# A change to a kernel

A Trainium2 kernel in raw Bass. Each change is traced through the code before it is run; then its result is given, and at the end why.

## The inputs

From the reference program:

~~~python
kernel_name = 'mk_perceiver_d1_seqx_r8_b17c1d'
~~~

The reference program's inputs, by name, type and shape:

~~~text
x: float32 [2, 128, 128]
ctx_1024: float32 [2, 2048, 128]
L0_xattn_Wq: float32 [128, 128]
L0_xattn_bq: float32 [128]
L0_xattn_Wk: float32 [128, 128]
L0_xattn_bk: float32 [128]
L0_xattn_Wv: float32 [128, 128]
L0_xattn_bv: float32 [128]
L0_xattn_Wo: float32 [128, 128]
L0_xattn_bo: float32 [128]
L0_attn_qkv_w: float32 [384, 128]
L0_attn_proj_w: float32 [128, 128]
L0_attn_proj_b: float32 [128]
L0_attn_slopes: float32 [16]
L0_ffn_keys: float32 [16, 128]
L0_ffn_w1: float32 [16, 512, 128]
L0_ffn_b1: float32 [16, 512]
L0_ffn_w2: float32 [16, 128, 512]
L0_ffn_b2: float32 [16, 128]
L0_ffn_rw: float32 [16, 128]
L0_ffn_rb: float32 [16]
~~~

## The kernel

This version passes the check below. Parts that the changes do not touch are left out, as marked.

~~~python
import numpy as np
import concourse.bass as bass
from concourse import mybir
from contextlib import ExitStack
B, S, D, H = 2, 128, 128, 16
DK = D // H
CTX = 2048
E, F, TOP = 16, 512, 4
FC = F // 128
NK = CTX // 128
PAIRS = H // 2
GH = 4
NG = H // GH
HALF = 64
M_ROWS = 3
TERM0 = 16
TERMS = [(0, 0), (0, 1), (0, 2), (1, 0), (1, 1), (2, 0)]
STACKS = [(0, 0, 2), (0, 2, PAIRS), (1, 0, PAIRS)]
K_RUNS = [(0, 3), (3, 2), (5, 1)]
SCALE = DK ** -0.5
LN_EPS = 1e-5
CLIP = 1e-12
MAX_BIAS = 8.0
MINUS_ONES2 = 0xBF80BF80 - (1 << 32)
def build(nc, x, ctxT, wq, wk, wv, wo, bqk, bv, bo, qkvw, projw, projb, slopes,
          keysT, w1, b1, w2, b2, rwT, rb, ident_in, blocks_in, rot_in, dist_in, tri_in, quart_in, sumrow_in, sel3_in, out):
    fp32, bf16, i32 = mybir.dt.float32, mybir.dt.bfloat16, mybir.dt.int32
    ALU, ACT, AX = mybir.AluOpType, mybir.ActivationFunctionType, mybir.AxisListType
    with ExitStack() as es:
        def sb(name, shape, dt=fp32):
            return es.enter_context(nc.sbuf_tensor(name, shape, dt))
        def sem(name):
            return es.enter_context(nc.semaphore(name))
        ident = sb("ident", [128, 128])
        identb = sb("identb", [128, 128], bf16)
        blocks = sb("blocks", [128, H])
        blocksb = sb("blocksb", [128, H], bf16)
        rot = sb("rot", [128, 2, DK])
        dist = sb("dist", [128, 128])
        tri = sb("tri", [128, E, E])
        quart = sb("quart", [128, GH])
        sumrow = sb("sumrow", [128, GH])
        xs = sb("xs", [128, B, D])
        cT = sb("cT", [128, B, CTX])
        wqs, wks, wvs, wos = (sb(n, [128, 128]) for n in ("wqs", "wks", "wvs", "wos"))
        qkvs = sb("qkvs", [128, 3 * D])
        projs = sb("projs", [128, D])
        cols = sb("cols", [128, 2])
        bvB, boB, pbB, slB = (sb(n, [128, w]) for n, w in (("bvB", D), ("boB", D), ("pbB", D), ("slB", H)))
        w1s = sb("w1s", [128, E * F])
        b1s = sb("b1s", [128, E * FC])
        b2s = sb("b2s", [E, D])
        keys_s, rw_s = sb("keys_s", [128, E]), sb("rw_s", [128, E])
        rb_s = sb("rb_s", [1, E])
        kst = sb("kst", [128, B, PAIRS, CTX], bf16)
        alibi = sb("alibi", [128, H, 128])
        kr = sb("kr", [128, 2, 1024])
        kmx = sb("kmx", [128, B * H])
        vau = sb("vau", [128, B * NK, H, DK + 1])
        qst = sb("qst", [128, PAIRS, 2, B * S], bf16)
        qf = sb("qf", [128, B * S])
        qr = sb("qr", [128, B * S])
        qp = sb("qp", [128, len(TERMS), B * S], bf16)
        NE = 4
        ex = sb("ex", [128, NE, 512])
        mx2 = sb("mx2", [128, B, H, 4])
        mx = sb("mx", [128, B, H])
        mxr = sb("mxr", [128, GH])
        mpad = sb("mpad", [128, 2, GH // 2, 128], bf16)
        oS = sb("oS", [128, B, 512])
        zero = sb("zero", [128, 8])
        expo = sb("expo", [128, 64])
        st = sb("st", [128, B, 6])
        mv = sb("mv", [128, B, 2])
        rstd = sb("rstd", [128, B])
        xn = sb("xn", [128, B, D])
        xT = sb("xT", [128, B * S])
        rec = sb("rec", [128, B, H])
        cn = sb("cn", [128, B, D])
        cnT = sb("cnT", [128, B * S])
        qsq = sb("qsq", [128, B * S])
        blbk = sb("blbk", [128, H])
        kmaxc = sb("kmaxc", [B * H, 1])
        kbc = sb("kbc", [B * H, 128])
        count = sb("count", [128, B])
        fk = sb("fk", [128, 2, 128], bf16)
        fq = sb("fq", [128, 2, 2, 128], bf16)
        fv = sb("fv", [128, GH, DK + 1])
        fo = sb("fo", [128, 128])
        facc = sb("facc", [128, 128])
        sm = sb("sm", [128, B, H])
        sl8 = sb("sl8", [128, H])
        qT = sb("qT", [128, B, 128])
        kq = sb("kq", [128, B, GH, 128])
        rope0 = sb("rope0", [128, 3, 2 * D])
        neg = sb("neg", [128, 128])
        gk = sb("gk", [128, E])
        ksq2 = sb("ksq2", [128, E])
        lg = sb("lg", [128, B, E])
        lmx = sb("lmx", [128, B])
        x2s = sb("x2s", [128, B])
        rk = sb("rk", [128, B, E])
        wr = sb("wr", [128, B, E])
        wsum = sb("wsum", [128, B])
        wT = sb("wT", [E, B * S])
        sel3 = sb("sel3", [3 * E, E])
        sel3b = sb("sel3b", [3 * E, E], bf16)
        wr3 = sb("wr3", [128, B, 3, E], bf16)
        wrr = sb("wrr", [128, B, E])
        w3T = sb("w3T", [3 * E, B * S], bf16)
        nrm = sb("nrm", [128, B, H])
        qbk = sb("qbk", [128, B, H])
        sumq = sb("sumq", [128, B, H])
        low = sb("low", [128, B, H])
        onec = sb("onec", [128, 128])
        flag = sb("flag", [1, B], i32)
        parts_d = nc.dram_tensor("parts_d", [B, 2, 3, DK * PAIRS, CTX], bf16).ap()
        qparts_d = nc.dram_tensor("qparts_d", [2, len(TERMS), DK * PAIRS, B * S], bf16).ap()
        kflat = kst[:].rearrange("p b r k -> p (b r k)").bitcast(fp32)
        w2s = kflat[:, 0:E * FC * D].rearrange("p (n d) -> p n d", d=D)
        sc = [v.rearrange("p (h k) -> p h k", h=H) for v in (cT[:, 1, :], kflat[:, 12288:14336])]
        pT = [cT[:, b, :].rearrange("p (h k) -> p h k", h=H) for b in range(B)]
        cflat = cT[:].rearrange("p b k -> p (b k)")
        rope = [rope0[:], kflat[:, 8192:8192 + 6 * D].rearrange("p (t n) -> p t n", t=3)]
        rankw = [kflat[:, 10240 + 512 * n:10752 + 512 * n].rearrange("p (b e f) -> p b e f", b=B, e=E) for n in range(2)]
        yT = kflat[:, 12288:12544]
        fe, fC = kr[:, 0, 0:512], kr[:, 0, 512:1024]
        kp = w1s[:, 0:6144].bitcast(bf16).rearrange("p (n t k) -> p n t k", n=2 * B, t=3)
        ksq = ex[:].rearrange("p n k -> p (n k)").bitcast(bf16).rearrange("p (n k) -> p n k", n=2 * NG)
        hid = [cflat[:, 1024 * i:1024 * (i + 1)].rearrange("p (f t) -> p f t", f=FC) for i in range(4)]
        ps = es.enter_context(nc.psum_tensor("ps", [128, 8, 512], fp32))
        d_x, d_w, d_wq, d_wv, d_q, d_wt, d_w2, d_out, d_const, d_bl, d_bv = (sem("d_" + n) for n in (
            "x", "w", "wq", "wv", "q", "wt", "w2", "out", "const", "bl", "bv"))
        d_c0 = sem("d_c00")
        d_c = [sem(f"d_c{n}") for n in range(2 * B)]
        d_kb = [sem(f"d_kb{n}") for n in range(len(STACKS))]
        d_kd = [sem(f"d_kd{n}") for n in range(2 * B)]
        d_qd = sem("d_qd")
        d_fg, d_fc, d_fs = ([sem(f"d_{n}{b}") for b in range(B)] for n in ("fg", "fc", "fs"))
        f_C, f_Cc, f_sc, f_ex, f_max, f_pv, f_add, f_end, f_clr = ([sem(f"s_f_{n}{b}") for b in range(B)] for n in (
            "C", "Cc", "sc", "ex", "max", "pv", "add", "end", "clr"))
        s = {n: sem("s_" + n) for n in (
            "dve", "pool", "init", "rstd", "xn", "xT", "xTc", "q", "qf", "qparts", "kproj", "k0", "kr", "kparts",
            "ksq", "kn", "kmx", "v", "vau", "unitA", "redA", "mpad", "mT", "mrow", "scB", "exp", "pv", "blk", "kmxT",
            "ones", "v2", "zb", "va", "selb", "nrm", "lowa", "okc", "tab", "qkv", "rope", "qkT", "qkTc", "s2", "sc2",
            "ex2", "pT", "pTd", "pTa", "pv2", "lgt", "rex", "wts", "wTp", "wTc", "up", "gelu", "wb", "mul", "down",
            "yc", "yt", "oS", "oT", "bnd", "bndq", "cnt", "flag", "cn", "cnT", "cnTc", "o", "x1")}
        block = es.enter_context(nc.Block())
        def ring_jobs():
            out = []
            for u in range(8 * B * NG):
                out.append(("unit", u))
                if u % 8 == 0 and u:
                    out.append(("turn", u // 8 - 1))
            out.append(("turn", B * NG - 1))
            return out
        JOBS = ring_jobs()
        SLOT = {job: i % 2 for i, job in enumerate(JOBS)}
        BEFORE = {job: JOBS[i - 2] for i, job in enumerate(JOBS) if i >= 2}
        N_UNITS = 8 * B * NG
        TILES = B * NG * NK // 2
        def unit_of(u):
            g = u // 8
            return g // NG, 2 * (g % NG) + (u % 8) // 4, u % 4
        N_CONST = 17
        LEAD = 2
        AHEAD = 4
        TAIL = [2, 7]
        kst_v = kst[:].rearrange("p b r k -> p (b r) k")
        vau_v = vau[:].rearrange("p c h d -> p (c h) d")
        oS_v = oS[:].rearrange("p b n -> p (b n)")
        CHECK = TILES - 8 - LEAD
        def bad_rows(eng, b):
            eng.wait_ge(s["flag"], b + 1)
            return eng.value_load(flag[0:1, b:b + 1], min_val=0, max_val=128)
        def clip_moves(sp, b):
            with sp.If(bad_rows(sp, b)):
                with sp.Fori(0, NG) as n:
                    for r in range(2):
                        sp.dma_start(fq[:, r], qst[:, bass.ds(2 * n + r, 1), :, b * S:(b + 1) * S]
                                     .rearrange("p r a n -> p (r a) n")).then_inc(d_fg[b], 16)
                    sp.dma_start(fo[:], oS[:, b, bass.ds(128 * n, 128)]).then_inc(d_fg[b], 16)
                    with sp.Fori(0, NK) as c:
                        it = n * NK + c
                        sp.wait_ge(f_pv[b], it + 1)
                        sp.dma_start(fk[:], kst[:, b, bass.ds(2 * n, 2), bass.ds(128 * c, 128)]).then_inc(d_fc[b], 16)
                        sp.dma_start(fv[:], vau_v[:, bass.ds(c * H + n * GH + b * NK * H, GH), :]).then_inc(d_fc[b], 16)
                    sp.wait_ge(f_add[b], (n + 1) * NK)
                    sp.dma_start(oS[:, b, bass.ds(128 * n, 128)], facc[:]).then_inc(d_fs[b], 16)
                sp.wait_ge(d_fs[b], NG * 16)
                sp.wait_ge(f_end[b], 1)
        @block.sync
        def _(sp):
            sp.dma_start(wks[:], wk).then_inc(d_w, 16)
            sp.dma_start(cT[:, 0, 0:512], ctxT[0, :, 0:512]).then_inc(d_c0, 16)
            sp.dma_start(cT[:, 0, 512:1024], ctxT[0, :, 512:1024]).then_inc(d_c[0], 16)
            sp.dma_start(xs[:], x.rearrange("b s d -> s b d")).then_inc(d_x, 16)
            sp.dma_start(cols[:, 0:2], bqk).then_inc(d_w, 16)
            sp.dma_start(ident[:], ident_in).then_inc(d_x, 16)
            sp.dma_start(wqs[:], wq).then_inc(d_wq, 16)
            sp.dma_start(cT[:, 0, 1024:CTX], ctxT[0, :, 1024:CTX]).then_inc(d_c[1], 16)
            sp.dma_start(cT[:, 1, 0:1024], ctxT[1, :, 0:1024]).then_inc(d_c[2], 16)
            sp.dma_start(wvs[:], wv).then_inc(d_wv, 16)
            sp.dma_start(cT[:, 1, 1024:CTX], ctxT[1, :, 1024:CTX]).then_inc(d_c[3], 16)
            def parts_out(n):
                b, k0 = n // 2, 1024 * (n % 2)
                sp.wait_ge(s["kparts"], n + 1)
                for a in range(2):
                    sp.dma_start(parts_d[b, a, :, :, k0:k0 + 1024].rearrange("t r n -> r t n"), kp[HALF * a:HALF * a + HALF, n])\
                        .then_inc(d_kd[n], 16)
            def stack(i, parities=(0, 1)):
                b, p0, p1 = STACKS[i]
                sp.wait_ge(s["ones"], 2 * (b + 1))
                sp.wait_ge(d_kd[2 * b], 32)
                sp.wait_ge(d_kd[2 * b + 1], 32)
                for a in parities:
                    for t0, m in K_RUNS:
                        r0 = HALF * a + TERM0 + DK * t0
                        src = parts_d[b, a, 0:m].rearrange("t (d p) n -> (t d) p n", d=DK)
                        sp.dma_start(kst[r0:r0 + DK * m, b, p0:p1, :], src[:, p0:p1, :]).then_inc(d_kb[i], 16)
            parts_out(0)
            parts_out(1)
            sp.wait_ge(s["qparts"], 1)
            for a in range(2):
                sp.dma_start(qparts_d[a].rearrange("t r n -> r t n"), qp[HALF * a:HALF * a + HALF]).then_inc(d_qd, 16)
            stack(0, [0])
            sp.wait_ge(s["init"], 1)
            sp.wait_ge(d_qd, 32)
            for a in range(2):
                r0 = HALF * a + TERM0
                sp.dma_start(qst[r0:HALF * a + HALF, :, a, :],
                             qparts_d[a].rearrange("t (d p) n -> (t d) p n", d=DK)).then_inc(d_q, 16)
            stack(0, [1])
            stack(1)
            parts_out(2)
            parts_out(3)
            stack(2)
            for n in range(2 * B):
                sp.wait_ge(d_kd[n], 32)
            for n in range(4):
                sp.dma_start(w1s[:, n * E * F // 4:(n + 1) * E * F // 4], w1[:, n * E * F // 4:(n + 1) * E * F // 4])\
                    .then_inc(d_wt, 16)
            clip_moves(sp, 0)
            sp.wait_ge(s["scB"], NG * NK)
            for n in range(4):
                sp.dma_start(w2s[:, 16 * n:16 * n + 16, :], w2[:, 16 * n:16 * n + 16, :]).then_inc(d_w2, 16)
            clip_moves(sp, 1)
            sp.wait_ge(s["x1"], 1)
            sp.dma_start(out.rearrange("b s d -> s b d"), xs[:]).then_inc(d_out, 16)
            sp.wait_ge(d_out, 16)
        @block.gpsimd
        def _(pool):
            chain = [0]
            def link(ins):
                chain[0] += 1
                ins.then_inc(s["pool"], 1)
                pool.wait_ge(s["pool"], chain[0])
            def rstds(n, b0=0, b1=B):
                pool.wait_ge(s["rstd"], 2 * n + 1)
                pool.tensor_tensor(rstd[:, b0:b1], rstd[:, b0:b1], expo[:, b0:b1], ALU.pow).then_inc(s["rstd"], 1)
            pool.dma_start(blocks[:], blocks_in).then_inc(d_bl, 16)
            pool.dma_start(bvB[:], bv.broadcast_to([128, D])).then_inc(d_bv, 16)
            def ones(n):
                pool.memset(kst[:, n // 2, :, 1024 * (n % 2):1024 * (n % 2) + 1024].bitcast(i32), MINUS_ONES2).then_inc(s["ones"], 1)
            link(pool.memset(expo[:, 0:B], -0.5))
            link(pool.memset(expo[:, 32:64], 0.5))
            ones(0)
            rstds(0)
            for n in range(1, 2 * B):
                ones(n)
            link(pool.memset(onec[:], 1.0))
            link(pool.memset(mpad[:].bitcast(i32), 0))
            link(pool.memset(vau[:, :, :, DK:DK + 1], 1.0))
            pool.sem_inc(s["init"], 1)
            for n in range(B * NK // 4):
                if n == 0:
                    pool.wait_ge(d_bv, 16)
                pool.wait_ge(s["va"], n + 1)
                v4 = vau[:, 4 * n:4 * n + 4, :, 0:DK]
                pool.tensor_tensor(v4, v4, bvB[:].rearrange("p (h d) -> p h d", h=H).unsqueeze(1).broadcast_to([128, 4, H, DK]),
                                   ALU.add).then_inc(s["vau"], 1)
            pool.wait_ge(s["nrm"], 1)
            n32 = nrm[:].rearrange("p b h -> p (b h)")
            pool.tensor_tensor(n32, n32, expo[:, 32:64], ALU.pow).then_inc(s["nrm"], 1)
            for dst, src in ((wos[:], wo), (boB[:], bo.broadcast_to([128, D])), (qkvs[:], qkvw), (projs[:], projw),
                             (pbB[:], projb.broadcast_to([128, D])), (slB[:], slopes.broadcast_to([128, H])),
                             (rot[:], rot_in), (dist[:], dist_in), (tri[:], tri_in), (quart[:], quart_in), (sumrow[:], sumrow_in),
                             (b1s[:], b1), (b2s[:], b2), (keys_s[:], keysT), (rw_s[:], rwT), (rb_s[:], rb), (sel3[:], sel3_in)):
                pool.dma_start(dst, src).then_inc(d_const, 16)
            pool.wait_ge(d_const, 16 * N_CONST)
            link(pool.tensor_scalar(sl8[:], slB[:], MAX_BIAS, None, ALU.mult))
            link(pool.tensor_tensor(alibi[:], dist[:].unsqueeze(1).broadcast_to([128, H, 128]),
                                    sl8[:].unsqueeze(2).broadcast_to([128, H, 128]), ALU.mult))
            link(pool.memset(neg[:], -1.0))
            link(pool.tensor_scalar(gk[:], keys_s[:], 2.0, None, ALU.mult))
            link(pool.tensor_tensor(gk[:], gk[:], rw_s[:], ALU.add))
            link(pool.tensor_tensor(ksq2[:], keys_s[:], keys_s[:], ALU.mult))
            link(pool.tensor_tensor(xs[:], xs[:], boB[:].unsqueeze(1).broadcast_to([128, B, D]), ALU.add))
            pool.sem_inc(s["tab"], 1)
            rstds(1, 0, 1)
            rstds(2, 1, 2)
            rstds(3, 0, 1)
            rstds(4, 1, 2)
        @block.vector
        def _(dve):
            chain = [0]
            def link(ins):
                chain[0] += 1
                ins.then_inc(s["dve"], 1)
                dve.wait_ge(s["dve"], chain[0])
            def variances(bs):
                for b in bs:
                    last = dve.bn_stats(st[:, b, :], xs[:, b, :])
                link(last)
                for b in bs:
                    last = dve.bn_aggr(mv[:, b, :], st[:, b, :])
                link(last)
                b0, b1 = bs[0], bs[-1] + 1
                dve.tensor_scalar(rstd[:, b0:b1], mv[:, b0:b1, 1], LN_EPS, None, ALU.add).then_inc(s["rstd"], 1)
            def normed(n, bs):
                dve.wait_ge(s["rstd"], 2 * n + 2)
                for b in bs:
                    last = dve.tensor_scalar(xn[:, b, :], xs[:, b, :], mv[:, b, 0:1], rstd[:, b:b + 1],
                                             ALU.subtract, ALU.mult)
                last.then_inc(s["xn"], 1)
            def normed_turned(n, bs, src):
                dve.wait_ge(s["xT"], n + 1)
                dve.tensor_copy(xT[:, bs[0] * S:(bs[-1] + 1) * S], src).then_inc(s["xTc"], 1)
            def layer_norm(n):
                bs = range(B)
                variances(bs)
                normed(n, bs)
                normed_turned(n, bs, ps[:, 7, 0:B * S])
            dve.memset(qst[:].bitcast(i32), 0).then_inc(s["init"], 1)
            dve.wait_ge(d_x, 32)
            link(dve.tensor_copy(identb[:], ident[:]))
            layer_norm(0)
            def k_parts(n):
                k3 = [kp[:, n, t, :] for t in range(3)]
                rest = kr[:, n % 2]
                dve.wait_ge(s["k0"], 2 * (n + 1))
                if n == 0:
                    dve.wait_ge(d_w, 16 * 2)
                if n >= 2:
                    dve.wait_ge(s["kparts"], n - 1)
                dve.scalar_tensor_tensor(out=rest, in0=ps[:, 2 * (n % 2):2 * (n % 2) + 2, :].rearrange("p a k -> p (a k)"),
                                         scalar=cols[:, 1:2], in1=k3[0], op0=ALU.add, op1=ALU.subtract).then_inc(s["kr"], 1)
                dve.wait_ge(s["kr"], n + 1)
                link(dve.tensor_copy(k3[1], rest))
                dve.tensor_tensor(k3[2], rest, k3[1], ALU.subtract).then_inc(s["kparts"], 1)
            k_parts(0)
            k_parts(1)
            dve.wait_ge(s["qf"], 2)
            link(dve.tensor_tensor(qr[:], qf[:], qp[:, 0, :], ALU.subtract))
            link(dve.tensor_copy(qp[:, 3:5, :], qr[:].unsqueeze(1).broadcast_to([128, 2, B * S])))
            dve.tensor_tensor(qp[:, 5, :], qr[:], qp[:, 3, :], ALU.subtract).then_inc(s["qparts"], 1)
            dve.wait_ge(d_bl, 16)
            dve.tensor_copy(blocksb[:], blocks[:]).then_inc(s["blk"], 1)
            for n in range(2, 2 * B):
                k_parts(n)
            def norms_max():
                dve.wait_ge(s["kn"], 1)
                dve.tensor_reduce(out=kmx[:].rearrange("p (b h) -> p b h", b=B), in_=ps[:, 6, :].rearrange("p (b c h) -> p b h c", b=B, h=H),
                                  axis=AX.X, op=ALU.max).then_inc(s["kmx"], 1)
                dve.tensor_tensor(qsq[:], qf[:], qf[:], ALU.mult)
                dve.tensor_scalar(blbk[:], blocks[:], cols[:, 1:2], None, ALU.mult).then_inc(s["bndq"], 1)
            def norms_over_all():
                dve.wait_ge(s["kmxT"], 1)
                link(dve.tensor_reduce(out=kmaxc[:], in_=ps[0:B * H, 3, 0:128], axis=AX.X, op=ALU.max))
                dve.tensor_scalar(kbc[:], kmaxc[:].broadcast_to([B * H, 128]), 1.02, None, ALU.mult).then_inc(s["bnd"], 1)
            def bound_terms():
                dve.wait_ge(s["bnd"], 2)
                bnd = [ps[:, 7, 256 + B * H * t:256 + B * H * (t + 1)].rearrange("p (b h) -> p b h", b=B) for t in range(3)]
                link(dve.tensor_copy(sumq[:], bnd[0]))
                link(dve.tensor_copy(qbk[:], bnd[2]))
                dve.tensor_tensor(nrm[:], sumq[:], bnd[1], ALU.mult).then_inc(s["nrm"], 1)
                dve.wait_ge(s["nrm"], 1)
                dve.memset(ps[:, 7, :], 0.0).then_inc(s["zb"], 1)
            def maxima(u):
                b, pair, f = unit_of(u)
                bank = 2 * SLOT["unit", u]
                dve.wait_ge(s["unitA"], u + 1)
                dve.tensor_reduce(out=mx2[:, b, 2 * pair:2 * pair + 2, f], in_=ps[:, bank:bank + 2, :],
                                  axis=AX.X, op=ALU.max).then_inc(s["redA"], 1)
                if u % 8 == 7:
                    g = u // 8
                    hs = slice(GH * (g % NG), GH * (g % NG) + GH)
                    dve.wait_ge(s["redA"], u + 1)
# ... lines 389 to 398 left out
            def normalise(b, bank, before):
                dve.wait_ge(s["oT"], before + b + 1)
                o = ps[:, bank, :].rearrange("p (n g c) -> p n g c", n=NG, g=GH)
                r4 = rec[:, b, :].rearrange("p (n g) -> p n g", n=NG)
                link(dve.reciprocal(r4, o[:, :, :, DK]))
                dve.tensor_tensor(cn[:, b, :].rearrange("p (n g d) -> p n g d", n=NG, g=GH), o[:, :, :, 0:DK],
                                  r4.unsqueeze(3).broadcast_to([128, NG, GH, DK]), ALU.mult).then_inc(s["cn"], 1)
            def lowest(b):
                if b == 0:
                    dve.wait_ge(s["nrm"], 2)
                link(dve.tensor_tensor(low[:, b], qbk[:, b], nrm[:, b], ALU.subtract))
                dve.tensor_tensor(low[:, b], low[:, b], mx[:, b], ALU.subtract).then_inc(s["lowa"], 1)
            def check(b):
                dve.wait_ge(s["oT"], b + 1)
                link(dve.tensor_copy(sumq[:, b, :].rearrange("p (n g) -> p n g", n=NG),
                                     ps[:, 4 * b, :].rearrange("p (n g c) -> p n g c", n=NG, g=GH)[:, :, :, DK]))
                dve.wait_ge(s["okc"], b + 1)
                link(dve.scalar_tensor_tensor(out=qbk[:, b], in0=sumq[:, b], scalar=1.01 * CLIP, in1=nrm[:, b],
                                              op0=ALU.mult, op1=ALU.is_le))
                dve.tensor_reduce(out=count[:, b:b + 1], in_=qbk[:, b], axis=AX.X, op=ALU.min).then_inc(s["cnt"], 1)
                dve.wait_ge(s["cnt"], 2 * b + 2)
                dve.tensor_scalar(flag[0:1, b:b + 1], ps[0:1, 4 * b + 1, 0:1], -1.0, 128.0, ALU.mult, ALU.add).then_inc(s["flag"], 1)
# ... lines 421 to 441 left out
            def heads_turned(b):
                dve.wait_ge(s["cnT"], b + 1)
                dve.tensor_copy(cnT[:, b * S:(b + 1) * S], ps[:, 4 * b + 1, 0:128]).then_inc(s["cnTc"], 1)
            def project_in(b):
                dve.wait_ge(s["o"], b + 1)
                link(dve.tensor_tensor(xs[:, b, :], xs[:, b, :], ps[:, 4 * b + 1, 128:256], ALU.add))
                variances([b])
            def rotate(b):
                dve.wait_ge(s["qkv"], b + 1)
                qk = ps[:, 4 * b + 2, 0:2 * D].rearrange("p (h a d) -> p h a d", h=2 * H, a=2)
                t, u = (rope[b][:, n].rearrange("p (h a d) -> p h a d", h=2 * H, a=2) for n in range(2))
                cs, sn = (rot[:, n, :].rearrange("p (a d) -> p a d", a=2) for n in range(2))
                h2 = [128, 2 * H, DK // 2]
                for a in range(2):
                    dve.tensor_tensor(t[:, :, a], qk[:, :, a], cs[:, a].unsqueeze(1).broadcast_to(h2), ALU.mult)
                    last = dve.tensor_tensor(u[:, :, a], qk[:, :, 1 - a], sn[:, a].unsqueeze(1).broadcast_to(h2), ALU.mult)
                link(last)
                dve.tensor_tensor(rope[b][:, 2], rope[b][:, 0], rope[b][:, 1], ALU.add).then_inc(s["rope"], 1)
            def qk_turned(b):
                dve.wait_ge(s["qkT"], b + 1)
                dve.tensor_copy(qT[:, b, :], ps[:, 4 * b + 3, 0:128])
                dve.tensor_tensor(kq[:, b], ps[:, 4 * b + 3, 128:256].unsqueeze(1).broadcast_to([128, GH, 128]),
                                  quart[:].unsqueeze(2).broadcast_to([128, GH, 128]), ALU.mult).then_inc(s["qkTc"], 1)
            def self_unit(u):
                b, hs = u // NG, slice(GH * (u % NG), GH * (u % NG) + GH)
                dve.wait_ge(s["s2"], u + 1)
                link(dve.scalar_tensor_tensor(out=sc[b][:, hs, :].rearrange("p h k -> p (h k)"), in0=ps[:, u, :], scalar=SCALE,
                                              in1=alibi[:, hs, :].rearrange("p h k -> p (h k)"), op0=ALU.mult, op1=ALU.add))
                link(dve.tensor_reduce(out=sm[:, b, hs], in_=sc[b][:, hs, :], axis=AX.X, op=ALU.max))
                dve.tensor_scalar(sm[:, b, hs], sm[:, b, hs], -1.0, None, ALU.mult).then_inc(s["sc2"], 1)
            def weights_back(u):
                dve.wait_ge(s["pT"], u + 1)
                dve.tensor_copy(pT[u // NG][:, 4 * (u % NG):4 * (u % NG) + 4, :],
                                ps[:, u, :].rearrange("p (h k) -> p h k", h=4)).then_inc(s["pTd"], 1)
            def heads_turned2(b):
                dve.wait_ge(s["cnT"], B + b + 1)
                dve.tensor_copy(cnT[:, b * S:(b + 1) * S], ps[:, TAIL[b], 0:128]).then_inc(s["cnTc"], 1)
            def project_in2(b):
                dve.wait_ge(s["o"], B + b + 1)
                link(dve.tensor_tensor(xs[:, b, :], xs[:, b, :], ps[:, TAIL[b], 128:256], ALU.add))
                variances([b])
            def sums2(b):
                dve.wait_ge(s["pv2"], b + 1)
                dve.tensor_copy(oS[:, b, :], ps[:, 4 * b, :]).then_inc(s["oS"], 1)
# ... lines 486 to 538 left out
            x2 = qsq[:].rearrange("p (b d) -> p b d", b=B)
            link(dve.tensor_tensor(x2, xn[:], xn[:], ALU.mult))
            link(dve.tensor_reduce(out=x2s[:], in_=x2, axis=AX.X, op=ALU.add))
            dve.wait_ge(s["lgt"], 1)
# ... lines 543 to 572 left out
            for e in range(E):
                dve.wait_ge(s["gelu"], FC * (e + 1))
                dve.wait_ge(s["wb"], e + 1)
                dve.tensor_tensor(hid[e % AHEAD], hid[e % AHEAD],
                                  ps[:, 4 + e % 2, 0:B * S].unsqueeze(1).broadcast_to([128, FC, B * S]), ALU.mult)\
                    .then_inc(s["mul"], 1)
            dve.wait_ge(s["down"], E)
# ... lines 580 to 583 left out
        def _(act):
            act.wait_ge(s["pool"], 1)
            act.activation(zero[:, 0:B], expo[:, 0:B], ACT.Exp)
            act.wait_ge(d_w, 16 * 2)
            def k_first(u):
                act.wait_ge(s["kproj"], u + 1)
                act.activation(kp[:, u // 2, 0, 512 * (u % 2):512 * (u % 2) + 512], ps[:, u % 4, :], ACT.Identity,
                               bias=cols[:, 1:2]).then_inc(s["k0"], 1)
            def k_square(u):
                act.wait_ge(s["kr"], u // 2 + 1)
                act.activation(ksq[:, u, :], ps[:, u % 4, :], ACT.Square).then_inc(s["ksq"], 1)
            def v_piece(n):
                act.wait_ge(s["v"], n + 1)
                act.activation(vau[:, 4 * n:4 * n + 4, :, 0:DK], ps[:, 4 + n % 2, :].rearrange("p (c h d) -> p c h d", c=4, h=H),
                               ACT.Copy).then_inc(s["va"], 1)
# ... lines 599 to 623 left out
            def least(b):
                act.wait_ge(s["lowa"], b + 1)
                act.activation(nrm[:, b], low[:, b], ACT.Exp, scale=SCALE).then_inc(s["okc"], 1)
            def clip_path(b):
                with act.If(bad_rows(act, b)):
                    with act.Fori(0, NG * NK) as it:
                        act.wait_ge(f_sc[b], it + 1)
                        act.activation(fe, ps[:, 4 * b + 1, :], ACT.Exp, scale=SCALE).then_inc(f_ex[b], 1)
            def v_self(b):
                act.wait_ge(s["qkv"], b + 1)
                act.wait_ge(s["rope"], b + 1)
                act.activation(vau[:, b, :, 0:DK], ps[:, 4 * b + 2, 2 * D:3 * D].rearrange("p (h d) -> p h d", h=H), ACT.Copy)\
                    .then_inc(s["v2"], 1)
            def self_exp(u):
                act.wait_ge(s["sc2"], u + 1)
                b = u // NG
                for h in range(GH * (u % NG), GH * (u % NG) + GH):
                    last = act.activation(sc[b][:, h, :], sc[b][:, h, :], ACT.Exp, bias=sm[:, b, h:h + 1])
                last.then_inc(s["ex2"], 1)
            def weights_back(u):
                act.wait_ge(s["pT"], u + 1)
                act.activation(pT[u // NG][:, 4 * (u % NG):4 * (u % NG) + 4, :], ps[:, u, :].rearrange("p (h k) -> p h k", h=4),
                               ACT.Copy).then_inc(s["pTa"], 1)
            def rows(g):
                b, r = g // NG, 2 * (g % NG)
                bank = 2 * SLOT["turn", g]
                act.wait_ge(s["mT"], g + 1)
                for a in range(2):
                    last = act.activation(
                        qst[HALF * a:HALF * a + M_ROWS, r:r + 2, a, b * S:(b + 1) * S],
                        ps[HALF * a:HALF * a + M_ROWS, bank, 0:128].bitcast(bf16).rearrange("p (r n) -> p r n", r=2), ACT.Copy)
                last.then_inc(s["mrow"], 1)
            def exps(t, a):
                e = 2 * t + a
                act.wait_ge(s["scB"], e + 1)
                if t >= 2:
                    act.wait_ge(s["pv"], t - 1)
                act.activation(ex[:, e % NE, :], ps[:, 4 + e % 3, :], ACT.Exp, scale=SCALE).then_inc(s["exp"], 1)
            rows(0)
            for t in range(TILES):
# ... lines 664 to 667 left out
                exps(t, 0)
                if t % 8 == 7 and t + 1 < TILES:
                    rows(t // 8 + 1)
                exps(t, 1)
                if t == TILES // 2:
                    act.wait_ge(s["pv"], TILES // 2)
                    act.activation(oS[:, 0, :], ps[:, 7, :], ACT.Copy).then_inc(s["oS"], 1)
            act.wait_ge(d_const, 16 * N_CONST)
            act.activation(sel3b[:], sel3[:], ACT.Copy).then_inc(s["selb"], 1)
            least(1)
# ... lines 678 to 694 left out
            for e in range(E):
                if e >= AHEAD:
                    act.wait_ge(s["down"], e - AHEAD + 1)
                for n in range(FC):
                    act.wait_ge(s["up"], 2 * e + n // 2 + 1)
                    act.activation(hid[e % AHEAD][:, n, :], ps[:, (2 * e + n // 2) % 4, 256 * (n % 2):256 * (n % 2) + 256], ACT.Gelu,
                                   bias=b1s[:, FC * e + n:FC * e + n + 1]).then_inc(s["gelu"], 1)
        @block.tensor
        def _(pe):
            cTf = cT[:].rearrange("p b k -> p (b k)")
            def norms(u):
                pe.wait_ge(s["ksq"], u + 1)
                if u == 0:
                    pe.wait_ge(s["blk"], 1)
                for c in range(4):
                    c0 = H * (4 * u + c)
                    last = pe.matmul(ps[:, 6, c0:c0 + H], ksq[:, u, 128 * c:128 * c + 128], blocksb[:], start=True, stop=True)
                if u == B * NG - 1:
                    last.then_inc(s["kn"], 1)
            def norms_turned():
                pe.wait_ge(s["kmx"], 1)
                pe.transpose(ps[0:B * H, 3, 0:128], kmx[:], ident[:]).then_inc(s["kmxT"], 1)
            def bound():
                pe.wait_ge(s["bndq"], 1)
                for b in range(B):
                    c0 = 256 + H * b
                    pe.matmul(ps[:, 7, c0:c0 + H], qsq[:, b * S:(b + 1) * S], blocks[:], start=True, stop=True)
                    c0 += 2 * B * H
                    pe.matmul(ps[:, 7, c0:c0 + H], qf[:, b * S:(b + 1) * S], blbk[:], start=True, stop=True)
                pe.wait_ge(s["bnd"], 1)
                pe.matmul(ps[:, 7, 256 + B * H:256 + 2 * B * H], kbc[:], ident[0:B * H, 0:B * H], start=True, stop=True)\
                    .then_inc(s["bnd"], 1)
            def keys(u):
                if u == 0:
                    pe.wait_ge(d_c0, 16)
                else:
                    pe.wait_ge(d_c[u // 2], 16)
                if u >= 4:
                    pe.wait_ge(s["ksq"], u - 3)
                    pe.wait_ge(s["kr"], u // 2 - 1)
                pe.matmul(ps[:, u % 4, :], wks[:], cTf[:, 512 * u:512 * u + 512], start=True, stop=True)\
                    .then_inc(s["kproj"], 1)
            def vals(n):
                if n >= 2:
                    pe.wait_ge(s["va"], n - 1)
                pe.wait_ge(d_wv, 16)
                for j in range(4):
                    c = 4 * n + j
                    last = pe.matmul(ps[:, 4 + n % 2, 128 * j:128 * j + 128], cTf[:, 128 * c:128 * c + 128], wvs[:],
                                     start=True, stop=True)
                last.then_inc(s["v"], 1)
            pe.wait_ge(d_w, 16 * 2)
            keys(0)
            keys(1)
            pe.wait_ge(s["xn"], 1)
            for b in range(B):
                last = pe.transpose(ps[:, 7, b * S:(b + 1) * S], xn[:, b, :], ident[:])
            last.then_inc(s["xT"], 1)
            keys(2)
            keys(3)
            pe.wait_ge(s["xTc"], 1)
            pe.wait_ge(d_wq, 16)
            pe.matmul(ps[:, 7, 0:B * S], wqs[:], xT[:], start=True, stop=True).then_inc(s["q"], 1)
            vals(0)
# ... lines 759 to 765 left out
            def slot_free(job):
                if job in BEFORE:
                    kind, i = BEFORE[job]
                    if kind == "unit":
                        pe.wait_ge(s["redA"], i + 1)
                    else:
                        pe.wait_ge(s["mrow"], i + 1)
            def unit(u):
                b, pair, f = unit_of(u)
                bank = 2 * SLOT["unit", u]
                if u == 0:
                    pe.wait_ge(d_q, 32)
                    pe.wait_ge(s["ksq"], NG * B)
                    pe.wait_ge(s["kr"], 2 * B)
                for i, (bs, p0, _) in enumerate(STACKS):
                    if (bs, p0, 0) == (b, pair, f):
                        pe.wait_ge(d_kb[i], 32 * len(K_RUNS))
                slot_free(("unit", u))
                for a in range(2):
# ... lines 785 to 789 left out
            def turn(g):
                pe.wait_ge(s["mpad"], g + 1)
                slot_free(("turn", g))
                for r in range(2):
                    last = pe.transpose(ps[:, 2 * SLOT["turn", g], 64 * r:64 * r + 64].bitcast(bf16), mpad[:, g % 2, r, :], identb[:])
                last.then_inc(s["mT"], 1)
# ... lines 796 to 816 left out
            def values(t):
# ... lines 818 to 820 left out
                if t == 0:
                    pe.wait_ge(s["zb"], 1)
                if g % NG == 0 and t % 2 == 0:
                    pe.wait_ge(s["vau"], NG * b + (t % 8) // 2 + 1)
                if t == TILES // 2:
# ... lines 826 to 847 left out
            def turn_sums(b):
                for n in range(NG):
                    last = pe.transpose(ps[:, 4 * b, 128 * n:128 * n + 128], oS[:, b, 128 * n:128 * n + 128], ident[:])
                return last
            def sums_out(b):
                pe.wait_ge(s["oS"], b + 1)
                if b == 0:
                    pe.wait_ge(s["redA"], N_UNITS)
                    pe.wait_ge(s["mrow"], B * NG)
                else:
                    pe.wait_ge(s["exp"], 2 * TILES)
                turn_sums(b).then_inc(s["oT"], 1)
            def count_good(b):
                pe.wait_ge(s["cnt"], 2 * b + 1)
                pe.matmul(ps[0:1, 4 * b + 1, 0:1], count[:, b:b + 1], onec[:, 0:1], start=True, stop=True).then_inc(s["cnt"], 1)
            def clip_path(b):
                with pe.If(bad_rows(pe, b)):
                    pe.wait_ge(d_const, 16 * N_CONST)
                    pe.sem_inc(f_pv[b], 1)
                    with pe.Fori(0, NG) as n:
# ... lines 868 to 887 left out
            def turn_heads(b):
                pe.wait_ge(s["cn"], b + 1)
                pe.transpose(ps[:, 4 * b + 1, 0:128], cn[:, b, :], ident[:]).then_inc(s["cnT"], 1)
            def project_out(b):
                pe.wait_ge(s["cnTc"], b + 1)
                pe.wait_ge(d_const, 16 * N_CONST)
                pe.matmul(ps[:, 4 * b + 1, 128:256], cnT[:, b * S:(b + 1) * S], wos[:], start=True, stop=True).then_inc(s["o"], 1)
            def turn_normed(b):
                pe.wait_ge(s["xn"], b + 2)
                pe.transpose(ps[:, 4 * b + 1, 256:384], xn[:, b, :], ident[:]).then_inc(s["xT"], 1)
            def project_qkv(b):
                pe.wait_ge(s["xTc"], b + 2)
                pe.matmul(ps[:, 4 * b + 2, 0:3 * D], xT[:, b * S:(b + 1) * S], qkvs[:], start=True, stop=True).then_inc(s["qkv"], 1)
            def turn_qk(b):
                pe.wait_ge(s["rope"], b + 1)
                for a in range(2):
                    last = pe.transpose(ps[:, 4 * b + 3, 128 * a:128 * a + 128], rope[b][:, 2, 128 * a:128 * a + 128], ident[:])
                last.then_inc(s["qkT"], 1)
            def first_batch(t):
                if t == CHECK + 1:
                    sums_out(0)
                if t == CHECK + 2:
                    count_good(0)
                if t == CHECK + 3:
                    clip_path(0)
                if t == CHECK + 4:
                    turn_heads(0)
                if t == CHECK + 5:
                    project_out(0)
                if t == CHECK + 6:
                    turn_normed(0)
                if t == CHECK + 7:
                    project_qkv(0)
                if t == CHECK + 8:
                    turn_qk(0)
            for t in range(TILES):
                scores(t)
                if t % 8 == 7 and t + 1 < TILES:
                    turn(t // 8 + 1)
                if t + 8 + LEAD < N_UNITS:
                    unit(t + 8 + LEAD)
                if t:
                    values(t - 1)
                first_batch(t)
            values(TILES - 1)
            def scores2(u):
                b, n = u // NG, u % NG
                r = slice(32 * n, 32 * n + 32)
                if n == 0:
                    pe.wait_ge(s["qkTc"], b + 1)
                if n == 2:
                    pe.wait_ge(s["v2"], b + 1)
                pe.matmul(ps[:, u, :], qT[r, b, :], kq[r, b].rearrange("p h k -> p (h k)"),
                          start=True, stop=True, tile_position=(32 * n, 0)).then_inc(s["s2"], 1)
            def turn_weights(u):
                pe.wait_ge(s["ex2"], u + 1)
                for j in range(GH):
                    last = pe.transpose(ps[:, u, 128 * j:128 * j + 128], sc[u // NG][:, GH * (u % NG) + j, :], ident[:])
                last.then_inc(s["pT"], 1)
            def attend(u):
                b, n = u // NG, u % NG
                if u % 2:
                    pe.wait_ge(s["pTa"], u // 2 + 1)
                else:
                    pe.wait_ge(s["pTd"], u // 2 + 1)
                for j in range(GH):
                    last = pe.matmul(ps[32 * j:32 * j + DK + 1, 4 * b, 128 * n:128 * n + 128], vau[:, b, GH * n + j, :],
                                     pT[b][:, GH * n + j, :], start=True, stop=True, tile_position=(0, 32 * j))
                if n == NG - 1:
                    last.then_inc(s["pv2"], 1)
            def turn_heads2(b):
                pe.wait_ge(s["cn"], B + b + 1)
                pe.transpose(ps[:, TAIL[b], 0:128], cn[:, b, :], ident[:]).then_inc(s["cnT"], 1)
            def project_out2(b):
                pe.wait_ge(s["cnTc"], B + b + 1)
                pe.matmul(ps[:, TAIL[b], 128:256], cnT[:, b * S:(b + 1) * S], projs[:], start=True, stop=True).then_inc(s["o"], 1)
            def turn_normed2(b):
                pe.wait_ge(s["xn"], B + b + 2)
                pe.transpose(ps[:, TAIL[b], 256:384], xn[:, b, :], ident[:]).then_inc(s["xT"], 1)
            def up_part(e, b, n0):
                for n in (n0, n0 + 1):
                    f0, c0 = F * e + 128 * n, 256 * (n % 2) + S * b
                    last = pe.matmul(ps[:, (2 * e + n // 2) % 4, c0:c0 + S], w1s[:, f0:f0 + 128], xT[:, b * S:(b + 1) * S],
                                     start=True, stop=True)
                if b == B - 1:
                    last.then_inc(s["up"], 1)
            def turn_sums2(b):
                pe.wait_ge(s["oS"], B + b + 1)
                for n in range(NG):
                    last = pe.transpose(ps[:, 4 * b + 1, 128 * n:128 * n + 128], oS[:, b, 128 * n:128 * n + 128], ident[:])
                last.then_inc(s["oT"], 1)
            scores2(0)
            sums_out(1)
            scores2(1)
            count_good(1)
            scores2(2)
            clip_path(1)
            turn_weights(0)
            turn_heads(1)
            scores2(3)
            project_out(1)
            turn_weights(1)
            attend(0)
            turn_normed(1)
            turn_weights(2)
            attend(1)
            project_qkv(1)
            turn_weights(3)
            attend(2)
            turn_qk(1)
            attend(3)
            for u in range(4, 7):
                scores2(u)
            turn_weights(4)
            scores2(7)
            turn_weights(5)
            attend(4)
            turn_sums2(0)
            turn_weights(6)
            attend(5)
            turn_heads2(0)
            turn_weights(7)
            project_out2(0)
            attend(6)
            attend(7)
            turn_normed2(0)
            turn_sums2(1)
            pe.wait_ge(d_wt, 16 * 4)
            pe.wait_ge(s["xTc"], 4)
            up_part(0, 0, 0)
            turn_heads2(1)
            up_part(0, 0, 2)
            project_out2(1)
            pe.wait_ge(s["tab"], 1)
            logits = [ps[:, 6, E * b:E * (b + 1)] for b in range(B)]
            pe.matmul(ps[:, 6, 0:B * E], neg[:], ksq2[:].unsqueeze(1).broadcast_to([128, B, E]), start=True, stop=False)
            pe.matmul(ps[:, 6, 0:B * E], onec[0:1, :], rb_s[:].unsqueeze(1).broadcast_to([1, B, E]), start=False, stop=False)
            up_part(1, 0, 0)
            up_part(1, 0, 2)
            turn_normed2(1)
            for b in range(B):
                pe.wait_ge(s["xTc"], 4 + b)
                last = pe.matmul(logits[b], xT[:, b * S:(b + 1) * S], gk[:], start=False, stop=(b == B - 1))
            last.then_inc(s["lgt"], 1)
            def up(e):
                if e >= 2:
                    pe.wait_ge(s["gelu"], FC * (e - 1))
                for n in range(FC):
                    f0 = F * e + 128 * n
                    last = pe.matmul(ps[:, (2 * e + n // 2) % 4, 256 * (n % 2):256 * (n % 2) + 256], w1s[:, f0:f0 + 128], xT[:],
                                     start=True, stop=True)
                    if n % 2:
                        last.then_inc(s["up"], 1)
            def weights(e):
                if e >= 2:
                    pe.wait_ge(s["mul"], e - 1)
                if e == 1:
                    pe.wait_ge(s["wTc"], 2)
                pe.matmul(ps[:, 4 + e % 2, 0:B * S], sel3b[:, e:e + 1].broadcast_to([3 * E, 128]), w3T[:], start=True, stop=True)\
                    .then_inc(s["wb"], 1)
            def down(e):
                pe.wait_ge(s["mul"], e + 1)
                for n in range(FC):
                    last = pe.matmul(ps[:, 6, 0:B * S], w2s[:, FC * e + n, :], hid[e % AHEAD][:, n, :],
                                     start=False, stop=(e == E - 1 and n == FC - 1))
                last.then_inc(s["down"], 1)
            for e in range(2):
                up_part(e, 1, 0)
                up_part(e, 1, 2)
            up(2)
            pe.wait_ge(s["wts"], 1)
            for b in range(B):
                last = pe.transpose(ps[0:3 * E, 5, b * S // 2:(b + 1) * S // 2].bitcast(bf16),
                                    wr3[:, b].rearrange("p t e -> p (t e)"), identb[:])
            last.then_inc(s["wTp"], 1)
            for b in range(B):
                last = pe.transpose(ps[0:E, 7, b * S:(b + 1) * S], wr[:, b, :], ident[:])
            last.then_inc(s["wTp"], 1)
            pe.wait_ge(s["selb"], 1)
            pe.wait_ge(s["wTc"], 1)
            weights(0)
            up(3)
            pe.wait_ge(s["wTc"], 2)
            pe.matmul(ps[:, 6, 0:B * S], b2s[:], wT[:], start=True, stop=False)
            pe.wait_ge(d_w2, 16 * 4)
            for e in range(E):
                if e + 1 < E:
                    weights(e + 1)
                down(e)
                if e + AHEAD < E:
                    up(e + AHEAD)
            pe.wait_ge(s["yc"], 1)
            for b in range(B):
                last = pe.transpose(ps[:, 7, D * b:D * b + D], yT[:, b * S:(b + 1) * S], ident[:])
            last.then_inc(s["yt"], 1)
ROWS = np.arange(D).reshape(PAIRS, 2, DK).transpose(1, 2, 0).reshape(D)
def shape_tables():
    ident = np.eye(128, dtype=np.float32)
    blocks = np.eye(H, dtype=np.float32)[ROWS // DK]
    inv = (np.float32(1.0) / np.float32(10000.0) ** (np.arange(0, DK, 2, dtype=np.float32) / np.float32(DK)))
    freqs = np.arange(S, dtype=np.float32)[:, None] * inv[None, :].astype(np.float32)
    sin, cos = np.sin(freqs), np.cos(freqs)
    rot = np.stack([np.concatenate([cos, cos], 1), np.concatenate([-sin, sin], 1)], 1).astype(np.float32)
    pos = np.arange(S, dtype=np.float32)
    dist = np.minimum(pos[None, :] - pos[:, None], 0).astype(np.float32)
    tri = np.broadcast_to(np.tril(np.ones((E, E), np.float32), -1)[None], (128, E, E)).copy()
    quart = np.tile(np.repeat(np.eye(GH, dtype=np.float32), DK, axis=0), (NG, 1))
    sumrow = np.zeros((128, GH), np.float32)
    sumrow[32 * np.arange(GH) + DK, np.arange(GH)] = 1
    return {"ident": ident, "blocks": blocks, "rot": rot, "dist": dist, "tri": tri, "quart": quart, "sumrow": sumrow, "sel3": np.tile(np.eye(E, dtype=np.float32), (3, 1)),}
def kernel(**inputs):
    import numpy as _np
    import concourse.bacc as _bacc
    from concourse import mybir as _mybir
    from concourse.bass_utils import run_bass_kernel_spmd as _run
    i = {k: _np.asarray(v) for k, v in inputs.items()}
    p = "L0_xattn_"
    arrays = {
        "x": i["x"],
        "ctxT": i["ctx_1024"].transpose(0, 2, 1),
        "wq": i[p + "Wq"][ROWS].T, "wk": i[p + "Wk"][ROWS].T, "wv": i[p + "Wv"].T, "wo": i[p + "Wo"].T,
        "bqk": _np.stack([i[p + "bq"][ROWS], i[p + "bk"][ROWS]], axis=1), "bv": i[p + "bv"][None], "bo": i[p + "bo"][None],
        "qkvw": i["L0_attn_qkv_w"].T, "projw": i["L0_attn_proj_w"].T, "projb": i["L0_attn_proj_b"][None],
        "slopes": i["L0_attn_slopes"][None],
        "keysT": i["L0_ffn_keys"].T,
        "w1": i["L0_ffn_w1"].transpose(2, 0, 1).reshape(D, E * F),
        "b1": i["L0_ffn_b1"].reshape(E * FC, 128).T,
        "w2": i["L0_ffn_w2"].reshape(E, D, FC, 128).transpose(3, 0, 2, 1).reshape(128, E * FC, D),
        "b2": i["L0_ffn_b2"], "rwT": i["L0_ffn_rw"].T, "rb": i["L0_ffn_rb"][None],
        **shape_tables(),
    }
    nc = _bacc.Bacc("TRN2", target_bir_lowering=False, num_devices=1)
    feed, args = {}, []
    for name, a in arrays.items():
        feed["in_" + name] = _np.ascontiguousarray(a)
        args.append(nc.dram_tensor("in_" + name, a.shape, _mybir.dt.from_np(a.dtype), kind="ExternalInput").ap())
    args.append(nc.dram_tensor("out_x", (B, S, D), _mybir.dt.float32, kind="ExternalOutput").ap())
    build(nc, *args)
    return _run(nc, [feed], core_ids=[0]).results[0]["out_x"]
~~~

## The check

Each version is built for the chip and then run in the instruction-level simulator with its race detector on. The run must end, and the outputs must be finite and agree with the reference within bounds. A version can fail by a data race, a semaphore race, a deadlock, NaN or inf, wrong values, a read of memory that it has not written, or a refusal by the build. The simulator fills memory that was never written with NaN and refuses most reads of bytes that still belong to an earlier tile.

## Change 1, to the kernel above

~~~diff
--- before.py
+++ after.py
@@ -164,6 +164,7 @@
             return g // NG, 2 * (g % NG) + (u % 8) // 4, u % 4
         N_CONST = 17
         LEAD = 2
+        N_W = 8
         AHEAD = 4
         TAIL = [2, 7]
         kst_v = kst[:].rearrange("p b r k -> p (b r) k")
@@ -215,6 +216,8 @@
                 sp.wait_ge(d_kd[2 * b + 1], 32)
                 for a in parities:
                     for t0, m in K_RUNS:
+                        if i == 2 and (a, t0) != (0, 0):
+                            sp.wait_ge(d_kb[2], 16 * (len(K_RUNS) * a + [k for k, _ in K_RUNS].index(t0)))
                         r0 = HALF * a + TERM0 + DK * t0
                         src = parts_d[b, a, 0:m].rearrange("t (d p) n -> (t d) p n", d=DK)
                         sp.dma_start(kst[r0:r0 + DK * m, b, p0:p1, :], src[:, p0:p1, :]).then_inc(d_kb[i], 16)
@@ -232,18 +235,25 @@
                              qparts_d[a].rearrange("t (d p) n -> (t d) p n", d=DK)).then_inc(d_q, 16)
             stack(0, [1])
             stack(1)
+            sp.wait_ge(d_kb[1], 32 * len(K_RUNS))
             parts_out(2)
             parts_out(3)
             stack(2)
             for n in range(2 * B):
                 sp.wait_ge(d_kd[n], 32)
-            for n in range(4):
-                sp.dma_start(w1s[:, n * E * F // 4:(n + 1) * E * F // 4], w1[:, n * E * F // 4:(n + 1) * E * F // 4])\
+            sp.wait_ge(d_kb[2], 32 * len(K_RUNS))
+            for n in range(N_W):
+                if n >= 2:
+                    sp.wait_ge(d_wt, 16 * (n - 1))
+                sp.dma_start(w1s[:, n * E * F // N_W:(n + 1) * E * F // N_W], w1[:, n * E * F // N_W:(n + 1) * E * F // N_W])\
                     .then_inc(d_wt, 16)
             clip_moves(sp, 0)
             sp.wait_ge(s["scB"], NG * NK)
-            for n in range(4):
-                sp.dma_start(w2s[:, 16 * n:16 * n + 16, :], w2[:, 16 * n:16 * n + 16, :]).then_inc(d_w2, 16)
+            for n in range(N_W):
+                if n >= 2:
+                    sp.wait_ge(d_w2, 16 * (n - 1))
+                m = E * FC // N_W
+                sp.dma_start(w2s[:, m * n:m * n + m, :], w2[:, m * n:m * n + m, :]).then_inc(d_w2, 16)
             clip_moves(sp, 1)
             sp.wait_ge(s["x1"], 1)
             sp.dma_start(out.rearrange("b s d -> s b d"), xs[:]).then_inc(d_out, 16)
@@ -264,9 +274,9 @@
                 pool.memset(kst[:, n // 2, :, 1024 * (n % 2):1024 * (n % 2) + 1024].bitcast(i32), MINUS_ONES2).then_inc(s["ones"], 1)
             link(pool.memset(expo[:, 0:B], -0.5))
             link(pool.memset(expo[:, 32:64], 0.5))
-            ones(0)
             rstds(0)
-            for n in range(1, 2 * B):
+            pool.wait_ge(s["xn"], 1)
+            for n in range(2 * B):
                 ones(n)
             link(pool.memset(onec[:], 1.0))
             link(pool.memset(mpad[:].bitcast(i32), 0))
@@ -1012,7 +1022,7 @@
             attend(7)
             turn_normed2(0)
             turn_sums2(1)
-            pe.wait_ge(d_wt, 16 * 4)
+            pe.wait_ge(d_wt, 16 * N_W)
             pe.wait_ge(s["xTc"], 4)
             up_part(0, 0, 0)
             turn_heads2(1)
@@ -1069,7 +1079,7 @@
             up(3)
             pe.wait_ge(s["wTc"], 2)
             pe.matmul(ps[:, 6, 0:B * S], b2s[:], wT[:], start=True, stop=False)
-            pe.wait_ge(d_w2, 16 * 4)
+            pe.wait_ge(d_w2, 16 * N_W)
             for e in range(E):
                 if e + 1 < E:
                     weights(e + 1)
~~~

### Trace

1. The hunks, in order.
 - Constants: a new Python name `N_W = 8`.
 - `stack`: for `i == 2`, a wait on `d_kb[2]` before every DMA but the first; the buffer is `kst`, batch 1.
 - SP body: `sp.wait_ge(d_kb[1], 32 * len(K_RUNS))` goes in before `parts_out(2)`.
 - SP body: a wait on `d_kb[2]` precedes the w1 load. That load becomes 8 DMAs into `w1s`, with a wait on `d_wt` from `n = 2`.
 - SP body: the w2 load becomes 8 DMAs into `w2s` (which lies in `kst`), with a wait on `d_w2` from `n = 2`.
 - Pool: `ones(0)` moves behind `rstds(0)` and a new `pool.wait_ge(s["xn"], 1)`; the loop now covers n = 0..3.
 - PE: the final waits become `16 * N_W` on `d_wt` and on `d_w2`.

2. Names. `N_W` is a local of `build`, visible in the SP and PE closures. It is distinct from `d_w`. The `m` assigned in the SP body is not the `m` of `stack`, which is that function's own loop variable. The comprehension `[k for k, _ in K_RUNS]` gives `[0, 3, 5]`, so `.index(t0)` gives 0, 1, 2. No name error follows.

3. Does the `stack(2)` chain count correctly? The order is a=0 with t0 = 0, 3, 5, then a=1 with t0 = 0, 3, 5. The thresholds are none, 16, 32, 48, 64, 80. Before the second DMA only one has been issued, for a total of 16. Before the fourth, three have been issued, total 48. Before the last, five, total 80. Each threshold equals everything issued so far, so it is met only by the complete set. PE's own `pe.wait_ge(d_kb[i], 32 * len(K_RUNS))` is 96 = 6 x 16, also the full set. This part is exact.

4. Can the wait on `d_kb[1]` hang? `stack(1)` issues 6 DMAs, 96 in all, and the wait asks for 96. Their prerequisites are `ones >= 2`, `d_kd[0]` and `d_kd[1]` at 32. The latter two come from `parts_out(0)` and `parts_out(1)`, issued earlier. DVE's `k_parts(2)` waits on `k0` and `kparts`, not on `parts_out(2)`, so a later `parts_out(2)` holds nothing that this wait needs. It closes.

5. Does the moved `ones` form a cycle? Pool runs `rstds(0)`: it waits `rstd >= 1`, given by `variances` on DVE, and increments to 2. DVE's `normed(0, ...)` waits for 2 and gives `xn` = 1. That needs `d_x` at 32 and nothing from `ones`. Pool then passes `xn >= 1` and runs four memsets, so `ones` reaches 4. `stack(0)` and `stack(1)` ask for 2, `stack(2)` for 4. The memsets cover `kst[:, n // 2, ...]`, halves 0 and 1 of each batch: all four areas once. Every DMA that writes `kst` still waits for its batch's two memsets. Pool's `init` increment comes later, but the SP wait for `init >= 1` follows `qparts >= 1`, an increment that DVE issues after its own `qst` memset carrying `init`. The new order does not alter that relation.

6. Sizes of the w1 load. `E * F // N_W` is 16 x 512 / 8 = 1024 columns. Pieces run 0:1024, 1024:2048, up to 7168:8192, which is all of `w1s`. The first six overlie `kp`, whose DMA reads are covered by the four `d_kd[n] >= 32` waits before them. PE waits for 8 x 16 = 128, the total, so its data are complete before `up_part`.

7. What do the intermediate waits on `d_wt` count? The added line is `sp.wait_ge(d_wt, 16 * (n - 1))` for `n >= 2`.
 - n = 0: issued without a wait. Possible total 16.
 - n = 1: issued without a wait. Possible total 32.
 - n = 2: wait for 16, while DMAs 0 and 1 are both outstanding.
 - n = 3: wait for 32, with DMAs 0, 1 and 2 issued, possible total 48.
 - n = 7: wait for 96, with seven issued, possible total 112.
 In each case one DMA more than the threshold is in flight on the same semaphore.

8. Does an order between DMA 0 and DMA 1 remove the ambiguity? Both are issued on SP. The Trainium skill's DMA page says completion is not FIFO per issuing engine. Each participating SDMA engine posts its own +1, and with two DMAs in flight on one semaphore, early increments of the later one can fill the count of the earlier. For 128 partitions k is 16, so the value 16 can be, for example, 12 increments of DMA 0 and 4 of DMA 1. The same page asks for one semaphore per in-flight slot. Nothing in the printed code waits for DMA 0 alone before DMA 1 is issued, so the wait at n = 2 can be met by different increments.

9. Is data harmed by this? The pieces are disjoint, and PE reads only after 128, so the bytes of `w1s` are right on every schedule. The waits act as a throttle. The fault is therefore in the semaphore itself, and the check lists a semaphore race as a failure apart from data races.

10. The same question for w2. `m = 64 // 8 = 8`; pieces 0:8 to 56:64 cover `w2s`, which is `kflat[:, 0:8192]`, batch 0 of `kst`. `scB >= NG * NK` = 64 stands before the load, with two increments per tile and 32 tiles per batch, so batch 0 scores have run. The source slice has the same 8 rows of `n`, and the shape matches. PE waits for 128, the full total. The throttle `sp.wait_ge(d_w2, 16 * (n - 1))` repeats step 7's pattern: at n = 2, 16 of a possible 32.

11. Do other partial waits stand in the printed code in this form? `d_c0` is kept apart from `d_c[0]`, `d_wq` and `d_wv` from `d_w`, and `d_const` is awaited only at 16 x 17. `d_x` is awaited at 32, its total. `d_qd` at 32 and `d_q` at 32 are totals too. So the new throttles differ in kind from these waits. The uses of `d_fg` and `d_fc` by PE lie in omitted lines and are not changed.

12. Deadlock over the throttles: each threshold is below what has been issued, so each wait is eventually met. `clip_moves(0)` comes later than before, but the w1 DMAs need nothing from it. No hang appears, and no new operand or space is involved beyond DMA slices.

13. Weighing. The `d_kb` chains, the moved memsets, the slices and PE's totals hold. The one defect is the throttle with two DMAs in flight on one semaphore. It is met first at `d_wt >= 16` before the third w1 piece, then again on `d_w2`. The forecast is a semaphore race report. The remaining doubt is whether the detector treats same-queue DMAs as completing in order, in which case the version would pass, since no data depend on these waits.

Verdict before the run: it fails with a semaphore race (chance of passing: 24 in 100).

### Result

The version failed with a semaphore race.

~~~text
SemaphoreRace: SP (I-126) waits for semaphore $105 d_wt >= 16, which can be met by SP (I-123) (incremented it to 16) and also by SP (I-124) (incremented it to 32): on hardware the wait may pass after either.
~~~

## Trying a fix

Steps 7 and 8 found it. I-126 is the wait `d_wt >= 16` before piece n = 2; I-123 and I-124 are pieces 0 and 1, both outstanding. The repair needs one semaphore per in-flight slot, for `d_w2` too, since step 10 shows the same slip there.

~~~diff
--- before.py
+++ after.py
@@ -133,4 +133,5 @@
             "x", "w", "wq", "wv", "q", "wt", "w2", "out", "const", "bl", "bv"))
         d_c0 = sem("d_c00")
+        d_wts, d_w2s = [d_wt, sem("d_wt1")], [d_w2, sem("d_w21")]
         d_c = [sem(f"d_c{n}") for n in range(2 * B)]
         d_kb = [sem(f"d_kb{n}") for n in range(len(STACKS))]
@@ -245,14 +246,14 @@
             for n in range(N_W):
                 if n >= 2:
-                    sp.wait_ge(d_wt, 16 * (n - 1))
+                    sp.wait_ge(d_wts[n % 2], 16 * (n // 2))
                 sp.dma_start(w1s[:, n * E * F // N_W:(n + 1) * E * F // N_W], w1[:, n * E * F // N_W:(n + 1) * E * F // N_W])\
-                    .then_inc(d_wt, 16)
+                    .then_inc(d_wts[n % 2], 16)
             clip_moves(sp, 0)
             sp.wait_ge(s["scB"], NG * NK)
             for n in range(N_W):
                 if n >= 2:
-                    sp.wait_ge(d_w2, 16 * (n - 1))
+                    sp.wait_ge(d_w2s[n % 2], 16 * (n // 2))
                 m = E * FC // N_W
-                sp.dma_start(w2s[:, m * n:m * n + m, :], w2[:, m * n:m * n + m, :]).then_inc(d_w2, 16)
+                sp.dma_start(w2s[:, m * n:m * n + m, :], w2[:, m * n:m * n + m, :]).then_inc(d_w2s[n % 2], 16)
             clip_moves(sp, 1)
             sp.wait_ge(s["x1"], 1)
@@ -1023,5 +1024,6 @@
             turn_normed2(0)
             turn_sums2(1)
-            pe.wait_ge(d_wt, 16 * N_W)
+            for n in range(2):
+                pe.wait_ge(d_wts[n], 16 * N_W // 2)
             pe.wait_ge(s["xTc"], 4)
             up_part(0, 0, 0)
@@ -1080,5 +1082,6 @@
             pe.wait_ge(s["wTc"], 2)
             pe.matmul(ps[:, 6, 0:B * S], b2s[:], wT[:], start=True, stop=False)
-            pe.wait_ge(d_w2, 16 * N_W)
+            for n in range(2):
+                pe.wait_ge(d_w2s[n], 16 * N_W // 2)
             for e in range(E):
                 if e + 1 < E:
~~~

Before piece n, exactly n // 2 pieces have been issued on its parity's semaphore, so 16 * (n // 2) is the full total there, and the next increment is ordered after the wait. At most two pieces stay in flight. PE waits for 64 on each semaphore, four pieces apiece. The new risks are two more semaphores, and a wait in left-out lines or another fault that the first report hid; both look small. Chance of passing: 88 in 100.

The patched version passed the check.

The run confirms that a semaphore for each in-flight piece removes the reported race, and no second fault showed; the patched version was not run on a chip. The patch cures the fault and gives up nothing of the throttle: at most two pieces of a load stay in flight. The `d_w2` half is the same repair, but no run tested it alone. The cost is two more semaphores.

## Why change 1 failed

The deciding rule is in the Trainium skill's DMA page: completion is not FIFO per issuing engine, and two DMAs in flight on one semaphore can fill the count between them. Before the change each load had four DMAs with no wait between them, and PE waited for 64, their full total.

By the code, a chip's results would not be harmed: the pieces are disjoint, and PE waited for 128. The failing version on a chip: not run.

The trace in hindsight. The forecast was right, by the true cause. Steps 7 and 8 decided it, and step 10 named the second place. Recounted: 96 against 112 at n = 7, 96 for six `kst` DMAs, 128 for PE, 64 for `scB`; all agree. The result settles the doubt of step 13: the checker does not take the increments of these two DMAs from one queue as ordered for the wait on `d_wt`. Step 10 leans on the left-out `scores` for its `scB` increments, though `exps` waiting for `e + 1` supports them. Step 11's words on PE's use of `d_fg` and `d_fc` concern left-out lines.

To carry over. When a throttle is added to a run of DMAs, compare each wait's threshold with the total issued so far on that semaphore; if more has been issued than the wait asks for, the wait is safe only where the further DMAs were issued after the counted ones were known to be complete. Otherwise wait for the full total, or give each in-flight slot its own semaphore.
